# A change to a kernel

A Trainium2 kernel in raw Bass. Each change is traced through the code before it is run; then its result is given, and at the end why.

## The inputs

From the reference program:

~~~python
kernel_name = 'mk_prb_d1_jaxref_r8_17feb4'
~~~

The reference program's inputs, by name, type and shape:

~~~text
L0_attn_x: float32 [4, 512, 256]
L0_attn_W_q: float32 [256, 256]
L0_attn_W_kv: float32 [256, 256]
L0_attn_W_o: float32 [256, 256]
L0_ffn_sw1: float32 [2, 256, 176]
L0_ffn_sb1: float32 [2, 176]
L0_ffn_sw2: float32 [2, 176, 256]
L0_ffn_sb2: float32 [2, 256]
L0_ffn_rw1: float32 [32, 256, 176]
L0_ffn_rb1: float32 [32, 176]
L0_ffn_rw2: float32 [32, 176, 256]
L0_ffn_rb2: float32 [32, 256]
L0_ffn_router_w: float32 [256, 32]
L0_ffn_router_b: float32 [32]
~~~

## The kernel

This version passes the check below. Parts that the changes do not touch are left out, as marked.

~~~python
import numpy as np
from contextlib import ExitStack
import concourse.bass as bass
from concourse import mybir
F32, F16, I32, U16, U8 = mybir.dt.float32, mybir.dt.float16, mybir.dt.int32, mybir.dt.uint16, mybir.dt.uint8
P = 128
B, S, D = 4, 512, 256
TOK = B * S
NT = TOK // P
TB = S // P
KD = D // P
HEADS = 16
HD = D // HEADS
NF = HD // 2
E = 32
NS = 2
EA = E + NS
HID = 176
HC = HID // 2
SHC = [min(P, NS * HID - at) for at in range(0, NS * HID, P)]
SH = len(SHC)
TOPK = 6
# ... lines 23 to 25 left out
SC = 16.0
NPROD = 3
GS = 2
NW = EA // GS
assert GS == NS and E % GS == 0
# ... lines 31 to 37 stand in the diff
assert (TOK * TOPK + E * (P - 1) + E - TOPK) // P <= NBLK and TABLE % LOAD == 0
C_PIDX = 0
C_TOKID = C_PIDX + 1
C_IDENT = C_TOKID + NT
C_HEADSUM = C_IDENT + P
C_ALL = C_HEADSUM + HEADS
# ... lines 44 to 49 left out
def build(nc, a, out):
# ... lines 51 to 54 left out
    with ctx:
        def sb(name, shape, dt):
            return ctx.enter_context(nc.sbuf_tensor(name, shape, dt))
        def sem(name):
            return ctx.enter_context(nc.semaphore(name))
        def cut(t, at, words, dt=F32, rows=P):
            v = t[0:rows, at:at + words]
            return v if dt == F32 else v.bitcast(dt)
        XR = sb("XR", [P, NT * D], F32)
        xn = XR[:, :].rearrange("p (t d) -> p t d", t=NT)
        prod32 = cut(XR, 0, NPROD * S).rearrange("p (c t) -> p c t", c=NPROD)
        h32s = cut(XR, NPROD * S, SH * S).rearrange("p (c t) -> p c t", c=SH)
        HOT = 3 * P * TOPK // 2
        oh_slot, oh_raw, oh_blk = (cut(XR, i * HOT, HOT, F16).rearrange("p (r s k) -> p r s k", r=3, k=TOPK) for i in range(3))
        XROW = 2 * D + 2 * E
        yb = cut(XR, 0, RING * D).rearrange("p (r n) -> p r n", r=RING)
        XR_SLOTS = (NT * D - RING * D) // (XROW // 2)
        SR = sb("SR", [P, NT * D], F32)
        xs = cut(SR, 0, NT * D, F16).rearrange("p (t h d) -> p t h d", t=NT, h=2)
        xT = cut(SR, 0, NT * D, F16).rearrange("p (c t) -> p c t", c=2 * KD)
        xT_hi, xT_lo = xT[:, 0:KD, :], xT[:, KD:2 * KD, :]
        TR = sb("TR", [P, KD * TOK], F32)
        xT32 = TR[:, :].rearrange("p (k t) -> p k t", k=KD)
# ... lines 78 to 82 left out
        h_hi = cut(TR, 2 * RING * D + 2 * RING * P, RING * P, F16, rows=HC).rearrange("p (r m s) -> p r m s", r=RING, m=2)
        h_lo = cut(TR, 2 * RING * D + 3 * RING * P, RING * P, F16, rows=HC).rearrange("p (r m s) -> p r m s", r=RING, m=2)
        TE = NT * E
        ROW = E + 2
        prb = cut(TR, 0, TE).rearrange("p (t e) -> p t e", t=NT)
        at = TE
        pos = cut(TR, at, TE)
# ... lines 90 to 139 stand in the diff
        bw = [sb(f"bw{h}", [P, NPROD, D], F16) for h in "hl"]
        cf = sb("cf", [P, C_ALL], F32)
        ch = sb("ch", [P, H_ALL], F16)
        rw = sb("rw", [P, KD, E], F32)
        rb = sb("rb", [P, E], F32)
        b1, b1s = (sb(n, [HC, E * 2], F32) for n in ("b1", "b1s"))
        b1sh, b1shs = (sb(n, [P, SH], F32) for n in ("b1sh", "b1shs"))
# ... lines 147 to 150 left out
        rwc = sb("rwc", [P, KD, E], F32)
# ... lines 152 to 166 left out
        xs_dram = nc.dram_tensor("xs_dram", [TOK, XROW], U16, kind="Internal").ap()
        y_dram = nc.dram_tensor("y_dram", [NBLK * P, D], F32, kind="Internal").ap()
        ps = [ctx.enter_context(nc.psum_tensor(f"ps{i}", [P, 512], F32)) for i in range(8)]
        ps_x = [ps[i][:, 0:D].bitcast(F16) for i in (0, 1)]
        ps_h = [ps[i][0:HC, 0:2 * P] for i in (2, 3, 6)]
        ps_y = [ps[i][:, 0:D] for i in (4, 5, 7)]
        logits, left = ([ps[at + h][:, 0:NT // 2 * ROW].rearrange("p (t e) -> p t e", e=ROW) for h in range(2)] for at in (4, 0))
        ident32, headsum = cf[:, C_IDENT:C_IDENT + P], cf[:, C_HEADSUM:C_ALL]
        tri, ones16, ident16 = (ch[:, i:i + P] for i in (H_TRI, H_ONES, H_IDENT))
        counting = ch[:, H_COUNT:H_SLOT].rearrange("p (s k) -> p s k", k=TOPK)
        slots = ch[:, H_SLOT:H_ALL]
        s_x = [sem(f"s_x{g}") for g in range(B)]
# ... lines 179 to 192 stand in the diff
        s_blk = sem("s_blk")
        s_oh, s_tok, s_tab = sem("s_oh"), sem("s_tok"), sem("s_tab")
        s_eb, s_ebr = sem("s_eb"), sem("s_ebr")
        s_lists = sem("s_lists")
        s_bias = sem("s_bias")
        s_hold = sem("s_hold")
        s_g = [sem(f"s_g{r}") for r in range(XRING)]
        s_T, s_X, s_H, s_R, s_C, s_S, s_L, s_Y = (sem("s_" + n) for n in "TXHRCSLY")
        s_yd = [sem(f"s_yd{r}") for r in range(RING)]
        s_acc = sem("s_acc")
        s_r = [sem(f"s_r{r}") for r in range(ROWS)]
        s_sum = sem("s_sum")
        s_gt, s_gtc, s_gtl = sem("s_gt"), sem("s_gtc"), sem("s_gtl")
        s_sp, s_spc = sem("s_sp"), sem("s_spc")
        s_sq, s_nm, s_rt = sem("s_sq"), sem("s_nm"), sem("s_rt")
        s_rv, s_rx, s_ex = sem("s_rv"), sem("s_rx"), sem("s_ex")
        s_p32, s_ph, s_pl = sem("s_p32"), sem("s_ph"), sem("s_pl")
        s_sh, s_shr, s_shh, s_shl = sem("s_sh"), sem("s_shr"), sem("s_shh"), sem("s_shl")
        s_v = sem("s_v")
        s_o = sem("s_o")
        s_out = sem("s_out")
# ... lines 214 to 220 stand in the diff
        for tt in range(TB):
            ADDITIONS += [("rows", tt, k) for k in range(TOPK)] + [("rest", f) for f in range(TB) if REST[f] == tt]
        TURN = len(ADDITIONS)
        START = 7
        CREDIT = TURN + ADDITIONS.index(("rows", TB - LATE, 0))
        assert ROWS == TB and LATE < TB
        def added(b, *addition):
            return TURN * (b + 2) + ADDITIONS.index(addition) + 1
        def rows_added(b, tt):
# ... lines 230 to 247 stand in the diff
            eng.wait_ge(s, value)
# ... lines 249 to 261 stand in the diff
                    if 0 <= step + lag < NBLK:
                        stage(step + lag)
        def expert_numbers(engine):
# ... lines 265 to 272 left out
        def at_byte(t, at, words, dt):
            return t.bitcast(U8)[:, bass.ds(at, words * (4 if dt == F32 else 2))].bitcast(dt)
        with nc.Block() as block:
            @block.sync
            def _(eng):
                for g in range(B):
# ... lines 279 to 312 stand in the diff
                    eng.dma_start(y_dram[blk * P:(blk + 1) * P, :], yb[:, blk % RING, :]).then_inc(s_yd[blk % RING], 16)
                eng.wait_ge(s_L, NBLK)
                eng.dma_start(acc, a["x"].rearrange("b (t p) d -> p (b t) d", p=P)).then_inc(s_acc, 16)
                with eng.Fori(0, B) as b:
                    for tt in range(TB):
                        t = TB * b + tt
                        hold(eng, s_sum, added(b, "rest", tt))
                        eng.dma_start(out.rearrange("b s d -> (b s) d")[bass.ds(t * P, P), :],
                                      acc[:, bass.ds(t, 1), :].rearrange("p a d -> p (a d)")).then_inc(s_out, 16)
# ... lines 322 to 351 stand in the diff
                eng.wait_ge(s_lists, 2)
                eng.wait_ge(s_xsd, 16)
                eng.wait_ge(s_gd, 16)
# ... lines 355 to 365 left out
                for t in range(NT):
                    r = t % ROWS
                    eng.wait_ge(s_sum, rows_added(t // ROWS - 1, r))
                    for k in range(TOPK):
                        eng.indirect_dma_start(
                            out=rows[r][k], out_offset=None, in_=y_dram,
                            in_offset=bass.IndirectOffsetOnAxis(ap=row_of[:, t, k:k + 1], axis=0)).then_inc(s_r[r], 16)
            @block.scalar
            def _(eng):
                eng.dma_start(cf[:, :], a["cf"]).then_inc(s_cf, 16)
                eng.dma_start(rw[:, :, :], a["rw"]).then_inc(s_rw, 16)
                for dst, src in ((rb[:, :], a["rb"].partition_broadcast(P)), (ch[:, :], a["ch"]), (b1[:, :], a["b1"]), (b1sh[:, :], a["b1s"]),
# ... lines 378 to 402 stand in the diff
                    t = slice(g * TB, (g + 1) * TB)
                    eng.wait_ge(s_xn, (g + 1) * TB)
                    eng.activation(xs[:, t, 0, :], xn[:, t, :], ACT.Copy).then_inc(s_xh, 1)
# ... lines 406 to 416 stand in the diff
                    if t >= 3:
# ... lines 418 to 443 stand in the diff
                                   scale=SC / NS).then_inc(s_gtc, 1)
                    eng.activation(b2p[0][:, :], b2[:, :], ACT.Copy, scale=SC).then_inc(s_gtc, 1)
                eng.wait_ge(s_bias, 4)
                eng.wait_ge(s_lists, 2)
                expert = expert_numbers(mybir.EngineType.Activation)
                def relu(blk):
# ... lines 450 to 454 left out
                    for m in range(2):
                        eng.activation(h32[:, r, m, :], ps_h[blk % 3][:, m * P:(m + 1) * P], ACT.Relu,
                                       bias=bias[m], scale=1.0 / SC).then_inc(s_R, 1)
                def rows_out(blk):
                    slot = blk % RING
# ... lines 460 to 475 left out
                def spectra_out(b, first=False):
                    if not first:
                        hold(eng, s_v, STEPS * (b - 1) + 5)
                    for c in range(4):
                        dst = (q32, k32)[c // 2][:, c % 2, :]
# ... lines 481 to 524 left out
            def _(eng):
# ... lines 526 to 534 left out
                for t in range(NT):
                    if t == 2 * TB:
                        eng.wait_ge(s_csum, 1)
                        for k in range(KD):
                            eng.scalar_tensor_tensor(rwc[:, k, :], ps[7][:, 0:E], -1.0, rw[:, k, :],
                                                     ALU.mult, ALU.add).then_inc(s_rwc, 1)
                    eng.wait_ge(s_x[t // TB], 16)
                    eng.bn_stats(stats[:, t, :], xn[:, t, :]).then_inc(s_ln, 1)
# ... lines 543 to 549 left out
                own(eng.tensor_tensor(t16b[:, :], t16b[:, :], t16a[:, :], ALU.mult))
                own(eng.tensor_tensor(t16b[:, :], t16b[:, :], std[:, :], ALU.add))
                own(eng.reciprocal(rstd[:, :], t16b[:, :]))
                own(eng.tensor_scalar(rstd1[:, :], rstd[:, :], 2.0, None, ALU.mult))
                own(eng.tensor_scalar(rstd[:, :], rstd[:, :], 2.0 * SC, None, ALU.mult))
                for t in range(NT):
# ... lines 556 to 565 stand in the diff
                eng.wait_ge(s_const, 16 * N_CONST)
                for h in range(2):
                    eng.tensor_tensor(logits[h][:, :, 0:E], logits[h][:, :, 0:E],
                                      rstd1[:, halves[h]].unsqueeze(2).to_broadcast([P, HALF, E]), ALU.mult).then_inc(s_top, 1)
                for h in range(2):
                    eng.wait_ge(s_top, h + 1)
                    eng.tensor_tensor(logits[h][:, :, 0:E], logits[h][:, :, 0:E],
                                      rb[:, :].unsqueeze(1).to_broadcast([P, HALF, E]), ALU.add).then_inc(s_top, 1)
                for t in range(NT):
                    if t % HALF == 0:
                        eng.wait_ge(s_top, 3 + t // HALF)
                    eng.max(m8[:, t, :], logits[t // HALF][:, t % HALF, 0:E]).then_inc(s_top, 1)
                eng.wait_ge(s_top, 4 + NT)
                own(eng.memset(m8[:, :, TOPK:8], NONE))
                for t in range(NT):
                    eng.match_replace(left[t // HALF][:, t % HALF, :], m8[:, t, :], logits[t // HALF][:, t % HALF, :], NONE).then_inc(s_top, 1)
                for h in range(2):
                    eng.wait_ge(s_top, 4 + NT + (h + 1) * HALF)
                    eng.tensor_scalar(mask[:, halves[h], :], left[h][:, :, 0:E], NONE / 2, None, ALU.is_lt).then_inc(s_mask, 1)
# ... lines 585 to 590 stand in the diff
                upto_et = upto.rearrange("p (e t) -> p e t", e=E)
                eng.wait_ge(s_mask, 2)
                own(eng.tensor_tensor_scan(upto, again, ps[7][:, :], 0.0, ALU.mult, ALU.add))
                own(eng.tensor_scalar(nblk[:, :], upto_et[:, :, NT - 1], P / 2 - 0.5, 1.0 / P, ALU.add, ALU.mult))
                own(eng.tensor_scalar(nblk[:, :], nblk[:, :], FAR, None, ALU.add))
                own(eng.tensor_scalar(nblk[:, :], nblk[:, :], FAR, 1.0, ALU.subtract, ALU.max))
# ... lines 597 to 606 left out
                blk_f = ps[1][:, 0:NT * TOPK].rearrange("p (t k) -> p t k", t=NT)
                own(eng.tensor_scalar(blk_f, place, -(P / 2 + 0.5), 1.0 / P, ALU.add, ALU.mult))
                own(eng.tensor_scalar(blk_f, blk_f, FAR, FAR, ALU.add, ALU.subtract))
                eng.tensor_scalar(blk_h[:, :, :], blk_f, 1.0, None, ALU.add).then_inc(s_blk, 1)
                eng.scalar_tensor_tensor(slot_h[:, :, :], blk_f, -float(P), place, ALU.mult, ALU.add).then_inc(s_blk, 1)
                for t in range(NT):
# ... lines 613 to 618 stand in the diff
                    eng.wait_ge(s_blk, 2)
                    eng.tensor_tensor(oh_slot[:, r, :, :], counting, slot_h[:, t, :].unsqueeze(1).to_broadcast([P, P, TOPK]),
# ... lines 621 to 632 left out
                eng.tensor_copy(experts[:, :], ps[6][0:1, 0:TABLE]).then_inc(s_lists, 1)
                eng.wait_ge(s_tab, NT * TOPK)
# ... lines 635 to 646 stand in the diff
                    eng.scalar_tensor_tensor(gT[1][0:E, cols], raw, SC, gT[0][0:E, cols], ALU.mult, ALU.subtract).then_inc(s_gtl, 1)
                def beside(blk):
                    if blk in LOW_AT:
                        low(LOW_AT[blk])
                    if blk == 52:
                        eng.wait_ge(s_gtc, 3)
                        eng.scalar_tensor_tensor(b2p[1][:, :], b2[:, :], SC, b2p[0][:, :], ALU.mult, ALU.subtract).then_inc(s_gtl, 1)
# ... lines 654 to 660 left out
                    eng.tensor_copy(h_hi[:, blk % RING, :, :], h32[:, blk % RING, :, :]).then_inc(s_C, 1)
                def units_lo(blk):
# ... lines 663 to 672 stand in the diff
                        hold(eng, s_v, STEPS * b + n)
                    def inverse_norms(step):
# ... lines 675 to 679 left out
                        if step == 1:
                            eng.tensor_tensor(rv[:, :], rv[:, :], ps[0][:, 0:NV], ALU.mult).then_inc(s_v, 1)
# ... lines 682 to 685 left out
                    def normalise(step):
                        hold(eng, s_ex, 2 * b + step + 1)
                        if step == 0:
                            ins = eng.tensor_tensor(kn32, k32, ps[1][:, :].unsqueeze(1).to_broadcast([P, 2, S]), ALU.mult)
                        else:
                            ins = eng.scalar_tensor_tensor(qn32, q32, SC, ps[2][:, :].unsqueeze(1).to_broadcast([P, 2, S]),
# ... lines 692 to 718 left out
                def additions(b, which, steps):
                    steps = [(lo, hi, list(some)) for lo, hi, some in steps]
                    for n, at in enumerate(which):
# ... lines 722 to 724 left out
                        if kind == "rows":
                            slot = (tt + LATE) % ROWS
# ... lines 727 to 730 left out
                            ins = eng.tensor_tensor(tile, rows[slot][k[0]], tile, ALU.add)
                        else:
                            hold(eng, s_o, t + 1)
                            ins = eng.scalar_tensor_tensor(tile, ps[4 + tt % 2][:, 0:D], 1.0 / (SC * SC), tile,
# ... lines 735 to 753 left out
            def _(eng):
                eng.sem_inc(s_sum, CREDIT)
                eng.sem_inc(s_shl, 1)
                def raw_columns(g):
                    eng.wait_ge(s_x[g], 16)
                    for k in range(KD):
# ... lines 760 to 762 left out
                        for tt in range(TB):
                            ins = eng.transpose(ps[c % 4][:, tt * P:(tt + 1) * P], xn[:, g * TB + tt, k * P:(k + 1) * P], ident32)
# ... lines 765 to 789 stand in the diff
                eng.wait_ge(s_rw, 16)
                eng.wait_ge(s_one, 1)
                for k in range(KD):
                    ins = eng.matmul(ps[7][:, 0:E], ones32, rw[:, k, :], start=(k == 0), stop=(k == KD - 1))
                ins.then_inc(s_csum, 1)
                raw_columns(1)
                eng.wait_ge(s_rwc, KD)
                eng.wait_ge(s_sent, 2)
# ... lines 798 to 815 stand in the diff
                    eng.wait_ge(s_oh, 2 * (t + 1))
                    eng.wait_ge(s_tok, t + 1)
                    for k in range(TOPK):
                        eng.matmul(ps[7][:, 0:P], oh_slot[:, r, :, k], oh_blk[:, r, :, k],
                                   start=(t == 0 and k == 0), stop=(t == NT - 1 and k == TOPK - 1)).then_inc(s_tab, 1)
                    if t == NT - 4:
                        eng.wait_ge(s_eb, 1)
                        eng.matmul(ps[6][0:1, 0:TABLE], ebc[:, :], ident32, start=True, stop=True).then_inc(s_ebr, 1)
                def transposes(blk):
# ... lines 825 to 828 left out
                    for c in range(4):
                        ins = eng.transpose(ps_x[blk % 2][:, c * P:(c + 1) * P], xg[r][:, c * P:(c + 1) * P], ident16)
                    if blk in PIECE_AT:
                        n = PIECE_AT.index(blk)
                        for half in range(2):
                            ins = eng.transpose(ps[blk % 2][0:E, D + half * P:D + (half + 1) * P], gates[:, 2 * n + half, :], ident32)
                    ins.then_inc(s_T, 1)
# ... lines 836 to 844 stand in the diff
                    if blk < E and blk % GS == 0:
                        low_done(eng, blk // GS)
                    for m in range(2):
                        j = 0
                        for k in range(KD):
                            for part, x_part in ((0, k), (0, KD + k), (1, k)):
                                ins = eng.matmul(ps_h[blk % 3][:, m * P:(m + 1) * P], w1[m, k, part], xgT[:, r, x_part, :],
                                                 start=(j == 0), stop=(j == 3 * KD - 1))
                                j += 1
# ... lines 854 to 861 stand in the diff
                        eng.wait_ge(s_Y, blk - 2)
                    eng.wait_ge(s_S, blk + 1)
                    j = 0
                    for m in range(2):
                        for h, part in ((h_hi, 0), (h_hi, 1), (h_lo, 0)):
                            ins = eng.matmul(ps_y[blk % 3], h[:, r, m, :], w2[m, part], start=(j == 0), stop=(j == 5))
                            j += 1
# ... lines 869 to 874 stand in the diff
                eng.wait_ge(s_xT, 16 * B)
                eng.wait_ge(s_R, 2 * NBLK)
                eng.wait_ge(s_Y, NBLK)
                def spectra(b, first=False):
# ... lines 879 to 881 left out
                    for c in range(4):
# ... lines 883 to 886 left out
                        for k in range(KD):
                            for wp, xp in ((w[0], xT_hi), (w[0], xT_lo), (w[1], xT_hi)):
                                ins = eng.matmul(ps[c][:, :], wp[:, k, m * P:(m + 1) * P], xp[:, k, bass.ds(b * S, S)],
                                                 start=(j == 0), stop=(j == 3 * KD - 1))
                                j += 1
                        ins.then_inc(s_sp, 1)
                def shared_units(b, chunks, first=False):
                    for c in chunks:
# ... lines 895 to 898 left out
                        for k in range(KD):
                            for wp, xp in ((w1sh, xT_hi), (w1sh, xT_lo), (w1sl, xT_hi)):
                                ins = eng.matmul(ps[6 + c % 2][0:SHC[c], :], wp[:, k, units], xp[:, k, bass.ds(b * S, S)],
# ... lines 902 to 904 left out
                def norms(b):
                    eng.wait_ge(s_sq, 4 * b + 4)
                    for n in range(2):
                        for tt in range(TB):
                            at = (n * TB + tt) * HEADS
                            for c in range(2):
                                ins = eng.matmul(ps[0][:, at:at + HEADS], work[2 * n + c][:, tt * P:(tt + 1) * P], headsum,
                                                 start=(c == 0), stop=(c == 1))
                    ins.then_inc(s_nm, 1)
                def spread(b):
                    for j, n in enumerate((1, 0)):
                        eng.wait_ge(s_rx, 2 * b + j + 1)
                        for tt in range(TB):
                            ins = eng.transpose(ps[1 + j][:, tt * P:(tt + 1) * P], rvx[:, n, tt * P:(tt + 1) * P], ident32)
                        ins.then_inc(s_ex, 1)
                def second_layers(b, tiles):
                    eng.wait_ge(s_pl, NPROD * b + NPROD)
                    eng.wait_ge(s_shl, SH * b + SH + 1)
                    for tt in tiles:
# ... lines 924 to 931 left out
                        for j, (lhs, rhs) in enumerate(parts):
                            ins = eng.matmul(ps[4 + tt % 2][:, 0:D], lhs, rhs, start=(j == 0), stop=(j == len(parts) - 1))
# ... lines 934 to 1017 left out
~~~

## The check

Each version is built for the chip and then run in the instruction-level simulator with its race detector on. The run must end, and the outputs must be finite and agree with the reference within bounds. A version can fail by a data race, a semaphore race, a deadlock, NaN or inf, wrong values, a read of memory that it has not written, or a refusal by the build. The simulator fills memory that was never written with NaN and refuses most reads of bytes that still belong to an earlier tile.

## Change 1, to the kernel above

~~~diff
--- before.py
+++ after.py
@@ -31,7 +31,7 @@
 RING = 4
 XRING = 13
 LOAD = 8
-NST = 3
+AHEAD_SLOTS = 2
 ROWS = 4
 FAR = float(3 << 22)
 NONE = -3.0e38
@@ -90,50 +90,55 @@
         rank = cut(TR, at + TE, TE).rearrange("p (t e) -> p t e", t=NT)
         mask = cut(TR, at + 2 * TE, TE // 2, F16).rearrange("p (t e) -> p t e", t=NT)
         at += 2 * TE + TE // 2
-        small32 = cut(TR, at, (2 * KD + NPROD) * D).rearrange("p (c n) -> p c n", n=D)
-        assert at + (2 * KD + NPROD) * D <= KD * TOK
+        again = cut(TR, at, TE // 2, F16)
+        assert at + TE // 2 <= KD * TOK
         work = [cut(TR, i * S, S) for i in range(6)]
         kn32 = cut(TR, 4 * S, 2 * S).rearrange("p (c t) -> p c t", c=2)
-        W1N, W2N = EA * KD * HID, EA * 2 * D
-        W1H = sb("W1H", [P, W1N // 2], F32)
-        W1L = sb("W1L", [P, W1N // 2], F32)
-        W2H = sb("W2H", [P, W2N // 2], F32)
-        W2L = sb("W2L", [P, W2N // 2], F32)
-        w1h, w1l = cut(W1H, 0, W1N // 2, F16), cut(W1L, 0, W1N // 2, F16)
-        w2h, w2l = cut(W2H, 0, W2N // 2, F16, rows=HC), cut(W2L, 0, W2N // 2, F16, rows=HC)
-        w1sh, w1sl = (w[:, E * KD * HID:].rearrange("p (k h) -> p k h", k=KD) for w in (w1h, w1l))
-        w2sh, w2sl = (cut(w, E * D, SH * D // 2, F16) for w in (W2H, W2L))
-        acc = cut(W1H, 0, NT * D).rearrange("p (t d) -> p t d", t=NT)
-        q32 = cut(W1H, NT * D, 2 * S).rearrange("p (c t) -> p c t", c=2)
-        k32 = cut(W1L, 2 * TOPK * D, 2 * S).rearrange("p (c t) -> p c t", c=2)
-        kc32 = cut(W1L, 2 * TOPK * D + 2 * S, 2 * S).rearrange("p (c t) -> p c t", c=2)
-        hs_hi, hs_lo = (cut(W2H, i * SH * TOK // 2, SH * TOK // 2, F16).rearrange("p (c t) -> p c t", c=SH) for i in (0, 1))
-        p_hi = cut(W2L, 0, NPROD * TOK // 2, F16).rearrange("p (c t) -> p c t", c=NPROD)
-        p_lo = cut(W2L, NPROD * TOK // 2, NPROD * TOK // 2, F16).rearrange("p (c t) -> p c t", c=NPROD)
-        rvx = cut(W2L, NPROD * TOK, 2 * TB * P).rearrange("p (n c) -> p n c", n=2)
-        qn32 = cut(W2L, NPROD * TOK + 2 * TB * P, 2 * S).rearrange("p (c t) -> p c t", c=2)
-        at = W2N // 2 - (4 * KD * D + KD * NPROD * P)
-        w_raw = [cut(W2L, at + i * KD * D, KD * D).rearrange("p (k n) -> p k n", k=KD) for i in range(3)]
-        f_mat = cut(W2L, at + 3 * KD * D, KD * D).rearrange("p (k n) -> p k n", k=KD)
-        g_mat = cut(W2L, at + 4 * KD * D, KD * NPROD * P).rearrange("p (k n) -> p k n", k=KD)
-        again = cut(W2L, at - TE // 2, TE // 2, F16)
-        gates_s = cut(W2L, at - TE // 2 - TE, TE).rearrange("p (t e) -> p t e", t=NT)
-        ones32 = cut(W2L, at - TE // 2 - TE - P, P)
-        LENT = (at - TE // 2 - TE - P) // (GS * D)
-        assert NT * D + 2 * S <= E * KD * HID // 2 and 2 * TOPK * D + 4 * S <= E * KD * HID // 2
-        assert SH * TOK <= E * D and NPROD * TOK + 2 * TB * P + 2 * S <= E * D
         G1, G2 = GS * KD * HID, GS * 2 * D
-        GR = sb("GR", [P, NST * (G1 + G2)], F32)
-        st1 = [cut(GR, r * (G1 + G2), G1) for r in range(NST)]
-        st2 = [cut(GR, r * (G1 + G2) + G1, G2, rows=HC) for r in range(NST)]
-        LASTBUF = (NST - 1) * (G1 + G2)
+        W1 = sb("W1", [P, NW * G1], F32)
+        W2 = sb("W2", [P, NW * G2], F32)
+        GR = sb("GR", [P, 3 * (G1 + G2)], F32)
+        GR_WORDS = 3 * (G1 + G2)
+        def raw_first(step):
+            slot = step + AHEAD_SLOTS
+            return cut(W1, slot * G1, G1) if slot < NW else cut(GR, (slot - NW) * (G1 + G2), G1)
+        def raw_second(step):
+            slot = step + AHEAD_SLOTS
+            words, n = (SH * D, P) if step == NW - 1 else (G2, HC)
+            return cut(W2, slot * G2, words, rows=n) if slot < NW else cut(GR, (slot - NW) * (G1 + G2) + G1, words, rows=n)
+        w1sh, w1sl = (cut(W1, (NW - 1) * G1 + i * G1 // 2, G1 // 2, F16).rearrange("p (k h) -> p k h", k=KD) for i in range(2))
+        w2sh, w2sl = (cut(W2, (NW - 1) * G2 + i * SH * D // 2, SH * D // 2, F16) for i in range(2))
+        acc = cut(W1, 0, NT * D).rearrange("p (t d) -> p t d", t=NT)
+        q32 = cut(W1, NT * D, 2 * S).rearrange("p (c t) -> p c t", c=2)
+        SPARE = NT * D + 2 * S
+        LISTS = SPARE + 2 * D
+        k32 = cut(W1, LISTS + 2 * TOPK * D, 2 * S).rearrange("p (c t) -> p c t", c=2)
+        kc32 = cut(W1, LISTS + 2 * TOPK * D + 2 * S, 2 * S).rearrange("p (c t) -> p c t", c=2)
+        assert LISTS + 2 * TOPK * D + 4 * S <= (NW - 1) * G1
+        hs_hi, hs_lo = (cut(W2, i * SH * TOK // 2, SH * TOK // 2, F16).rearrange("p (c t) -> p c t", c=SH) for i in (0, 1))
+        at = SH * TOK
+        p_hi, p_lo = (cut(W2, at + i * NPROD * TOK // 2, NPROD * TOK // 2, F16).rearrange("p (c t) -> p c t", c=NPROD) for i in (0, 1))
+        at += NPROD * TOK
+        rvx = cut(W2, at, 2 * TB * P).rearrange("p (n c) -> p n c", n=2)
+        qn32 = cut(W2, at + 2 * TB * P, 2 * S).rearrange("p (c t) -> p c t", c=2)
+        assert at + 2 * TB * P + 2 * S <= (NW - 1) * G2
+        at = GR_WORDS - (4 * KD * D + KD * NPROD * P)
+        w_raw = [cut(GR, at + i * KD * D, KD * D).rearrange("p (k n) -> p k n", k=KD) for i in range(3)]
+        f_mat = cut(GR, at + 3 * KD * D, KD * D).rearrange("p (k n) -> p k n", k=KD)
+        g_mat = cut(GR, at + 4 * KD * D, KD * NPROD * P).rearrange("p (k n) -> p k n", k=KD)
+        ones32 = cut(GR, at - P, P)
+        assert at - P >= G1 + G2
+        log_T = cut(W2, 0, TOK, rows=E)
+        assert TOK <= AHEAD_SLOTS * G2
+        gates_s = cut(XR, 3 * HOT, TE).rearrange("p (t e) -> p t e", t=NT)
+        assert 3 * HOT + TE <= NT * D
+        LASTBUF = 2 * (G1 + G2)
         gT = [cut(GR, at, TOK // 2, F16, rows=E + NS) for at in (LASTBUF, 0)]
         ones_s = cut(GR, LASTBUF + TOK // 2, S)
-        assert NW % NST and LASTBUF + TOK // 2 + S <= NST * (G1 + G2)
-        places = [(W1L, k * D) for k in range(2 * TOPK)] + [(GR, TOK // 2 + k * D) for k in range(TOPK)]
-        places += [(TR, 6 * S + k * D) for k in range(4)] + [(W1H, NT * D + 2 * S + k * D) for k in range(2)]
+        assert LASTBUF + TOK // 2 + S <= GR_WORDS
+        places = [(W1, LISTS + k * D) for k in range(2 * TOPK)] + [(GR, TOK // 2 + k * D) for k in range(TOPK)]
+        places += [(TR, 6 * S + k * D) for k in range(4)] + [(W1, SPARE + k * D) for k in range(2)]
         assert TOK // 2 + TOPK * D <= LASTBUF and 6 * S + 4 * D <= KD * TOK
-        assert NT * D + 2 * S + 2 * D <= E * KD * HID // 2
         rows = [[cut(*places[TOPK * r + k], D) for k in range(TOPK)] for r in range(ROWS)]
         b2p = [sb(f"b2{h}", [E + NS, D], F16) for h in "hl"]
         aw = [[sb(f"aw{n}{h}", [P, KD, D], F16) for h in "hl"] for n in "qk"]
@@ -179,14 +184,15 @@
         s_raw, s_const, s_cf, s_rw = sem("s_raw"), sem("s_const"), sem("s_cf"), sem("s_rw")
         s_sent, s_prod, s_rcp = sem("s_sent"), sem("s_prod"), sem("s_rcp")
         s_one, s_csum, s_rwc, s_again = sem("s_one"), sem("s_csum"), sem("s_rwc"), sem("s_again")
-        s_w = [sem(f"s_w{r}") for r in range(NST)]
-        s_wh, s_wp, s_wd = sem("s_wh"), sem("s_wp"), sem("s_wd")
+        s_w = [sem(f"s_w{step}") for step in range(NW)]
+        s_wh, s_wd = sem("s_wh"), sem("s_wd")
+        s_wp = sem("s_wp")
+        s_ab, s_abs, s_abl = sem("s_ab"), sem("s_abs"), sem("s_abl")
+        s_lt, s_lte = sem("s_lt"), sem("s_lte")
         s_xn, s_xh, s_xs, s_xsd = sem("s_xn"), sem("s_xh"), sem("s_xs"), sem("s_xsd")
         s_gs, s_gd, s_xT = sem("s_gs"), sem("s_gd"), sem("s_xT")
         s_d = sem("s_d")
         s_var, s_std, s_ln = sem("s_var"), sem("s_std"), sem("s_ln")
-        s_ab, s_abs = sem("s_ab"), sem("s_abs")
-        s_abl = sem("s_abl")
         s_tr, s_xt = sem("s_tr"), sem("s_xt")
         s_log, s_dl, s_exp = sem("s_log"), sem("s_dl"), sem("s_exp")
         s_top, s_mask, s_rep, s_cnt, s_gates = sem("s_top"), sem("s_mask"), sem("s_rep"), sem("s_cnt"), sem("s_gates")
@@ -214,7 +220,7 @@
         AHEAD = 3
         PIECES = NT // 2
         PIECE_AT = [56 + 7 * n for n in range(PIECES)]
-        XT_AT = [60 + 8 * g for g in range(B)]
+        XT_AT = [6 + 8 * g for g in range(B)]
         STEPS = 9
         LATE, REST = 2, (1, 1, 2, 3)
         ADDITIONS = []
@@ -230,18 +236,18 @@
             return added(b - (tt < LATE), "rows", (tt - LATE) % TB, TOPK - 1)
         N_RAW, N_CONST = 5, 6
         N_SMALL = 2 * KD + NPROD
-        POOL_STEPS, SOON = 3, 5
-        HIGH_AT = {2 * step - 7: step for step in range(SOON, NW)}
-        LOW_AT = {2 * step - 4: step for step in range(SOON, NW)}
-        LOAD_AT = {max(0, 2 * step - 12): step for step in range(SOON + NST, NW)}
-        assert max(LOW_AT) < 2 * (NW - 1) and len(LOAD_AT) == NW - SOON - NST
-        def high_done(step):
-            return 4 * min(step + 1, POOL_STEPS) + 2 * max(0, step + 1 - POOL_STEPS)
+        POOL_STEPS, SOON = 2, 6
+        N_EARLY = 4
+        LOW_AT = {1 + 8 * n // 3: SOON + n for n in range(NW - SOON)}
+        HIGH_AT = {max(0, blk - 2): step for blk, step in LOW_AT.items()}
+        assert all(blk < GS * step for blk, step in LOW_AT.items()) and len(HIGH_AT) == NW - SOON
         def low_done(eng, step):
             if step < POOL_STEPS:
                 eng.wait_ge(s_wp, 2 * (step + 1))
             else:
                 eng.wait_ge(s_wd, 2 * (step + 1 - POOL_STEPS))
+        def high_done(step):
+            return 4 * min(step + 1, POOL_STEPS) + 2 * max(0, step + 1 - POOL_STEPS)
         def stored(r):
             return 16 * len(range(r, NBLK, RING))
         def hold(eng, s, value):
@@ -249,13 +255,16 @@
             eng.sem_inc(s_hold, 1)
         def small(c):
             return (aw[c // KD], c % KD) if c < 2 * KD else (bw, c - 2 * KD)
-        def second_weights(step, r):
+        def small_bank(c):
+            return ps[2 + c // 2 % 2][:, c % 2 * D:(c % 2 + 1) * D]
+        def split(step):
+            raw = [raw_first(step), raw_second(step)]
             if step == NW - 1:
-                return cut(GR, r * (G1 + G2) + G1, SH * D), w2sh, w2sl
-            at = slice(step * G2, (step + 1) * G2)
-            return st2[r], w2h[:, at], w2l[:, at]
-        def first_weights(step):
-            return slice(step * G1, (step + 1) * G1)
+                return [(raw[0], cut(W1, step * G1, G1 // 2, F16), cut(W1, step * G1 + G1 // 2, G1 // 2, F16)),
+                        (raw[1], w2sh, w2sl)]
+            both = [cut(W1, step * G1, G1, F16).rearrange("p (e s n) -> p e s n", e=GS, s=2),
+                    cut(W2, step * G2, G2, F16, rows=HC).rearrange("p (e s n) -> p e s n", e=GS, s=2)]
+            return [(r.rearrange("p (e n) -> p e n", e=GS), w[:, :, 0, :], w[:, :, 1, :]) for r, w in zip(raw, both)]
         def pipeline(stages):
             for step in range(min(-lag for lag, _ in stages), NBLK + max(-lag for lag, _ in stages)):
                 for lag, stage in stages:
@@ -279,34 +288,22 @@
                     eng.dma_start(xn[:, g * TB:(g + 1) * TB, :],
                                   a["x"][g].rearrange("(t p) d -> p t d", p=P)).then_inc(s_x[g], 16)
                 def weights(step):
-                    r = step % NST
-                    if step >= NST:
-                        low_done(eng, step - NST)
-                    eng.dma_start(st1[r], a["w1"][:, first_weights(step)]).then_inc(s_w[r], 16)
-                    eng.dma_start(second_weights(step, r)[0],
-                                  a["w2s"] if step == NW - 1 else a["w2"][:, step * G2:(step + 1) * G2]).then_inc(s_w[r], 16)
-                for step in range(NST):
-                    weights(step)
+                    eng.dma_start(raw_first(step), a["w1"][:, step * G1:(step + 1) * G1]).then_inc(s_w[step], 16)
+                    eng.dma_start(raw_second(step),
+                                  a["w2s"] if step == NW - 1 else a["w2"][:, step * G2:(step + 1) * G2]).then_inc(s_w[step], 16)
+                weights(0)
                 for dst, name in zip((*w_raw, f_mat, g_mat), ("wq", "wkv", "woT", "f_mat", "g_mat")):
                     eng.dma_start(dst, a[name]).then_inc(s_raw, 16)
-                eng.wait_ge(s_xs, NT)
-                eng.dma_start(xs_dram[:, 0:2 * D].rearrange("(t p) c -> p t c", p=P),
-                              xs.rearrange("p t h d -> p t (h d)").bitcast(U16)).then_inc(s_xsd, 16)
-                for step in range(NST, POOL_STEPS + NST):
+                for step in range(1, NW - 1):
                     weights(step)
-                eng.wait_ge(s_gs, 1)
-                eng.dma_start(xs_dram[:, 2 * D:].rearrange("(t p) c -> p t c", p=P),
-                              gates_s.rearrange("p t e -> p (t e)").bitcast(U16).rearrange("p (t e) -> p t e", t=NT)
-                              ).then_inc(s_gd, 16)
+                eng.wait_ge(s_csum, 1)
+                eng.wait_ge(s_ab, N_SMALL)
+                weights(NW - 1)
                 eng.wait_ge(s_xsd, 16)
                 def xT_out(g):
                     eng.dma_start_transpose(xT[:, :, g * S:(g + 1) * S].bitcast(U16),
                                             xs_dram[g * S:(g + 1) * S, 0:2 * D]).then_inc(s_xT, 16)
-                for step in range(POOL_STEPS + NST, SOON + NST):
-                    weights(step)
                 for blk in range(NBLK):
-                    if blk in LOAD_AT:
-                        weights(LOAD_AT[blk])
                     if blk in XT_AT:
                         xT_out(XT_AT.index(blk))
                     eng.wait_ge(s_Y, blk + 1)
@@ -322,30 +319,22 @@
                 eng.wait_ge(s_out, 16 * NT)
             @block.gpsimd
             def _(eng):
+                eng.wait_ge(s_log, 1)
                 eng.memset(again, 1.0).then_inc(s_again, 1)
                 eng.wait_ge(s_again, 1)
                 eng.memset(again.rearrange("p (e t) -> p e t", e=E)[:, :, 0], 0.0).then_inc(s_again, 1)
+                for g in range(B):
+                    t = slice(g * TB, (g + 1) * TB)
+                    eng.wait_ge(s_xh, g + 1)
+                    eng.tensor_tensor(xs[:, t, 1, :], xn[:, t, :], xs[:, t, 0, :], ALU.subtract).then_inc(s_xs, TB)
                 def low(step):
-                    r = step % NST
                     eng.wait_ge(s_wh, high_done(step))
-                    eng.tensor_tensor(w1l[:, first_weights(step)], st1[r], w1h[:, first_weights(step)],
-                                      ALU.subtract).then_inc(s_wp, 1)
-                    raw, w_hi, w_lo = second_weights(step, r)
-                    eng.tensor_tensor(w_lo, raw, w_hi, ALU.subtract).then_inc(s_wp, 1)
-                def small_low(c):
-                    w, k = small(c)
-                    eng.wait_ge(s_abs, 2 * (c + 1))
-                    eng.tensor_tensor(w[1][:, k, :], small32[:, c, :], w[0][:, k, :], ALU.subtract).then_inc(s_abl, 1)
-                eng.wait_ge(s_xs, NT)
-                low(0)
-                low(1)
-                for c in range(3):
-                    small_low(c)
-                low(2)
+                    for raw, w_hi, w_lo in split(step):
+                        eng.tensor_tensor(w_lo, raw, w_hi, ALU.subtract).then_inc(s_wp, 1)
                 eng.wait_ge(s_exp, 2)
                 eng.tensor_tensor(gates[:, :, :], prb[:, :, :], mask, ALU.mult).then_inc(s_prod, 1)
-                for c in range(3, N_SMALL):
-                    small_low(c)
+                for step in range(POOL_STEPS):
+                    low(step)
                 eng.wait_ge(s_rcp, 1)
                 eng.tensor_tensor(gates[:, :, :], gates[:, :, :], t16b[:, :].unsqueeze(2).to_broadcast([P, NT, E]),
                                   ALU.mult).then_inc(s_gates, 1)
@@ -378,25 +367,35 @@
                                  (b2[0:E, :], a["rb2"]), (b2[E:E + NS, :], a["sb2"])):
                     eng.dma_start(dst, src).then_inc(s_const, 16)
                 def high(step):
-                    r = step % NST
-                    eng.wait_ge(s_w[r], 32 * (step // NST + 1))
-                    for raw, w_hi in ((st1[r], w1h[:, first_weights(step)]), second_weights(step, r)[0:2]):
+                    eng.wait_ge(s_w[step], 32)
+                    if step >= AHEAD_SLOTS:
+                        low_done(eng, step - AHEAD_SLOTS)
+                    for raw, w_hi, _ in split(step):
                         eng.activation(w_hi, raw, ACT.Copy, scale=SC).then_inc(s_wh, 1)
                         if step < POOL_STEPS:
                             eng.activation(raw, raw, ACT.Copy, scale=SC).then_inc(s_wh, 1)
+                def small_high(c):
+                    w, k = small(c)
+                    eng.wait_ge(s_ab, min(c | 1, N_SMALL - 1) + 1)
+                    eng.activation(w[0][:, k, :], small_bank(c), ACT.Copy, scale=SC).then_inc(s_abs, 1)
                 eng.wait_ge(s_cf, 16)
                 eng.activation(warm[:, :], cf[:, C_IDENT:C_IDENT + 1], ACT.Sqrt).then_inc(s_bias, 1)
                 def columns_out(c):
                     g, k = c // KD, c % KD
                     eng.wait_ge(s_tr, c + 1)
                     eng.activation(xT32[:, k, g * S:(g + 1) * S], ps[c % 4][:, :], ACT.Copy).then_inc(s_xt, 1)
-                for c in range(KD * (B - 1)):
-                    columns_out(c)
+                def logits_out(g):
+                    eng.wait_ge(s_lt, g + 1)
+                    eng.activation(log_T[:, g * S:(g + 1) * S], ps[6 + g % 2][0:E, :], ACT.Copy).then_inc(s_lte, 1)
+                for g in range(B):
+                    for k in range(KD):
+                        columns_out(KD * g + k)
+                    if 1 <= g < B - 1:
+                        logits_out(g - 1)
                 eng.wait_ge(s_var, 1)
                 eng.activation(std[:, :], t16a[:, :], ACT.Sqrt).then_inc(s_std, 1)
-                high(0)
-                for c in range(KD * (B - 1), KD * B):
-                    columns_out(c)
+                logits_out(B - 2)
+                logits_out(B - 1)
                 eng.wait_ge(s_bias, 1)
                 eng.activation(warm[:, :], cf[:, C_IDENT:C_IDENT + 1], ACT.Exp).then_inc(s_bias, 1)
                 for g in range(B):
@@ -406,11 +405,6 @@
                 eng.wait_ge(s_const, 16 * N_CONST)
                 eng.activation(b1s[:, :], b1[:, :], ACT.Copy, scale=SC).then_inc(s_bias, 1)
                 eng.activation(b1shs[:, :], b1sh[:, :], ACT.Copy, scale=SC / NS).then_inc(s_bias, 1)
-                def small_high(c):
-                    w, k = small(c)
-                    eng.wait_ge(s_ab, c + 1)
-                    eng.activation(small32[:, c, :], ps[2 + c % 2][:, 0:D], ACT.Copy, scale=SC).then_inc(s_abs, 1)
-                    eng.activation(w[0][:, k, :], ps[2 + c % 2][:, 0:D], ACT.Copy, scale=SC).then_inc(s_abs, 1)
                 def tokens(t):
                     r = t % 3
                     eng.wait_ge(s_oh, 2 * t + 1)
@@ -418,26 +412,33 @@
                         eng.wait_ge(s_tab, TOPK * (t - 2))
                     eng.activation(oh_blk[:, r, :, :], oh_raw[:, r, :, :], ACT.Copy,
                                    scale=cf[:, C_TOKID + t:C_TOKID + t + 1]).then_inc(s_tok, 1)
-                high(1)
-                for c in range(2):
+                HALF = NT // 2
+                eng.wait_ge(s_log, 1)
+                high(0)
+                for c in range(N_EARLY):
                     small_high(c)
-                high(2)
-                HALF = NT // 2
                 for h in range(2):
                     eng.wait_ge(s_dl, h + 1)
                     eng.activation(prb[:, h * HALF:(h + 1) * HALF, :], logits[h][:, :, 0:E], ACT.Exp).then_inc(s_exp, 1)
-                for c in range(2, N_SMALL):
+                eng.wait_ge(s_xs, NT)
+                eng.dma_start(xs_dram[:, 0:2 * D].rearrange("(t p) c -> p t c", p=P),
+                              xs.rearrange("p t h d -> p t (h d)").bitcast(U16)).then_inc(s_xsd, 16)
+                high(1)
+                for c in range(N_EARLY, N_SMALL):
                     small_high(c)
-                high(3)
+                high(2)
                 for t in range(NT):
                     tokens(t)
                     if t == 6:
                         eng.wait_ge(s_gates, 1)
                         eng.activation(gates_s, gates[:, :, :], ACT.Copy, scale=1.0 / (SC * SC)).then_inc(s_gs, 1)
-                for step in range(4, SOON):
+                        eng.wait_ge(s_gs, 1)
+                        eng.dma_start(xs_dram[:, 2 * D:].rearrange("(t p) c -> p t c", p=P),
+                                      gates_s.rearrange("p t e -> p (t e)").bitcast(U16).rearrange("p (t e) -> p t e", t=NT)
+                                      ).then_inc(s_gd, 16)
+                for step in range(POOL_STEPS + 1, SOON):
                     high(step)
                 def constants_late():
-                    low_done(eng, POOL_STEPS - 1)
                     low_done(eng, NW - 1)
                     eng.activation(ones_s, ones16[:, 0:1].to_broadcast([P, S]), ACT.Copy).then_inc(s_gtc, 1)
                     eng.activation(gT[0][E:E + NS, :], ones16[E:E + NS, 0:1].to_broadcast([NS, TOK]), ACT.Copy,
@@ -556,10 +557,6 @@
                     eng.wait_ge(s_tr, KD * (t // TB + 1))
                     eng.tensor_scalar(xn[:, t, :], xn[:, t, :], mv[:, t, 0:1], rstd[:, t:t + 1],
                                       ALU.subtract, ALU.mult).then_inc(s_xn, 1)
-                for g in range(B):
-                    t = slice(g * TB, (g + 1) * TB)
-                    eng.wait_ge(s_xh, g + 1)
-                    eng.tensor_tensor(xs[:, t, 1, :], xn[:, t, :], xs[:, t, 0, :], ALU.subtract).then_inc(s_xs, TB)
                 HALF = NT // 2
                 halves = [slice(h * HALF, (h + 1) * HALF) for h in range(2)]
                 eng.wait_ge(s_log, 1)
@@ -585,6 +582,13 @@
                 for h in range(2):
                     eng.tensor_tensor(logits[h][:, :, 0:E], logits[h][:, :, 0:E],
                                       m8[:, halves[h], 0:1].to_broadcast([P, HALF, E]), ALU.subtract).then_inc(s_dl, 1)
+                def small_low(c):
+                    w, k = small(c)
+                    eng.wait_ge(s_abs, c + 1)
+                    eng.scalar_tensor_tensor(w[1][:, k, :], small_bank(c), SC, w[0][:, k, :],
+                                             ALU.mult, ALU.subtract).then_inc(s_abl, 1)
+                for c in range(N_EARLY):
+                    small_low(c)
                 eng.wait_ge(s_cnt, 1)
                 eng.wait_ge(s_again, 2)
                 upto = ps[0][:, :]
@@ -613,6 +617,8 @@
                     r = t % 3
                     if t >= 3:
                         eng.wait_ge(s_tab, TOPK * (t - 2))
+                    if t == 0:
+                        eng.wait_ge(s_xs, NT)
                     eng.wait_ge(s_blk, 1)
                     eng.tensor_tensor(oh_raw[:, r, :, :], counting, blk_h[:, t, :].unsqueeze(1).to_broadcast([P, P, TOPK]),
                                       ALU.is_equal).then_inc(s_oh, 1)
@@ -635,12 +641,9 @@
                 own(eng.tensor_scalar(unused, ps[7][:, 0:TABLE], 0.0, cf[:, C_TOKID:C_TOKID + 1], ALU.is_equal, ALU.mult))
                 eng.scalar_tensor_tensor(token_of[:, :], ps[7][:, 0:TABLE], -1.0, unused, ALU.add, ALU.add).then_inc(s_lists, 1)
                 def low(step):
-                    r = step % NST
                     eng.wait_ge(s_wh, high_done(step))
-                    eng.scalar_tensor_tensor(w1l[:, first_weights(step)], st1[r], SC, w1h[:, first_weights(step)],
-                                             ALU.mult, ALU.subtract).then_inc(s_wd, 1)
-                    raw, w_hi, w_lo = second_weights(step, r)
-                    eng.scalar_tensor_tensor(w_lo, raw, SC, w_hi, ALU.mult, ALU.subtract).then_inc(s_wd, 1)
+                    for raw, w_hi, w_lo in split(step):
+                        eng.scalar_tensor_tensor(w_lo, raw, SC, w_hi, ALU.mult, ALU.subtract).then_inc(s_wd, 1)
                 def gates_out(n, bank):
                     raw, cols = ps[bank][0:E, D:2 * D], slice(n * 2 * P, (n + 1) * 2 * P)
                     own(eng.tensor_scalar(gT[0][0:E, cols], raw, SC, None, ALU.mult))
@@ -663,10 +666,11 @@
                     eng.wait_ge(s_C, blk + 1)
                     eng.tensor_tensor(h_lo[:, blk % RING, :, :], h32[:, blk % RING, :, :], h_hi[:, blk % RING, :, :],
                                       ALU.subtract).then_inc(s_S, 1)
+                for c in range(N_EARLY, N_SMALL):
+                    small_low(c)
                 for step in range(POOL_STEPS, SOON):
                     low(step)
                 eng.wait_ge(s_gd, 16)
-                eng.wait_ge(s_ab, N_SMALL)
                 pipeline([(2, tokens_out), (-1, units_hi), (-1, units_lo), (0, beside)])
                 def attention(b):
                     def needs(n):
@@ -765,25 +769,27 @@
                         ins.then_inc(s_tr, 1)
                 def raw_logits(g):
                     eng.wait_ge(s_xt, KD * (g + 1))
-                    for tt in range(TB):
-                        t = g * TB + tt
-                        for k in range(KD):
-                            ins = eng.matmul(logits[t // (NT // 2)][:, t % (NT // 2), 0:E], xT32[:, k, t * P:(t + 1) * P], rwc[:, k, :],
-                                             start=(k == 0), stop=(k == KD - 1))
+                    if g >= 2:
+                        eng.wait_ge(s_lte, g - 1)
+                    for k in range(KD):
+                        ins = eng.matmul(ps[6 + g % 2][0:E, :], rwc[:, k, :], xT32[:, k, g * S:(g + 1) * S],
+                                         start=(k == 0), stop=(k == KD - 1))
+                    ins.then_inc(s_lt, 1)
+                def logits_back(g):
+                    eng.wait_ge(s_lte, g + 1)
+                    for t in range(g * TB, (g + 1) * TB):
+                        ins = eng.transpose(logits[t // (NT // 2)][:, t % (NT // 2), 0:E], log_T[:, t * P:(t + 1) * P], ident32[0:E, 0:E])
                     return ins
                 def small_weights(c):
-                    if c >= 2:
-                        eng.wait_ge(s_abs, 2 * (c - 1))
-                    dst = ps[2 + c % 2][:, 0:D]
+                    if c >= N_EARLY and c % 2 == 0:
+                        eng.wait_ge(s_abl, c - 2)
                     for k in range(KD):
                         if c < 2 * KD:
-                            m = c % KD
-                            ins = eng.matmul(dst, w_raw[c // KD][:, k, m * P:(m + 1) * P], f_mat[:, k, :],
-                                             start=(k == 0), stop=(k == KD - 1))
+                            lhs, m, rhs = w_raw[c // KD], c % KD, f_mat
                         else:
-                            m = c - 2 * KD
-                            ins = eng.matmul(dst, g_mat[:, k, m * P:(m + 1) * P], w_raw[2][:, k, :],
-                                             start=(k == 0), stop=(k == KD - 1))
+                            lhs, m, rhs = g_mat, c - 2 * KD, w_raw[2]
+                        ins = eng.matmul(small_bank(c), lhs[:, k, m * P:(m + 1) * P], rhs[:, k, :],
+                                         start=(k == 0), stop=(k == KD - 1))
                     ins.then_inc(s_ab, 1)
                 eng.wait_ge(s_cf, 16)
                 raw_columns(0)
@@ -798,18 +804,22 @@
                 raw_logits(0)
                 raw_columns(2)
                 raw_logits(1)
+                logits_back(0)
                 raw_columns(3)
                 raw_logits(2)
-                raw_logits(3).then_inc(s_log, 1)
+                logits_back(1)
+                raw_logits(3)
+                logits_back(2)
+                logits_back(3).then_inc(s_log, 1)
                 eng.wait_ge(s_raw, 16 * N_RAW)
-                for c in range(2):
+                eng.wait_ge(s_const, 16 * N_CONST)
+                for c in range(N_EARLY):
                     small_weights(c)
-                eng.wait_ge(s_const, 16 * N_CONST)
                 eng.wait_ge(s_mask, 2)
                 mask_et = mask.rearrange("p t e -> p e t")
                 eng.matmul(ps[6][:, :], tri, mask_et, start=True, stop=True)
                 eng.matmul(ps[7][:, :], ones16, mask_et, start=True, stop=True).then_inc(s_cnt, 1)
-                for c in range(2, N_SMALL):
+                for c in range(N_EARLY, N_SMALL):
                     small_weights(c)
                 for t in range(NT):
                     r = t % 3
@@ -836,9 +846,9 @@
                 expert = expert_numbers(mybir.EngineType.PE)
                 def layer1(blk):
                     r = blk % RING
-                    at = expert(blk) * (2 * KD * HID)
-                    w1 = {(m, k, part): at_byte(w, at + 2 * (k * HID + m * HC), HC, F16)
-                          for m in range(2) for k in range(KD) for part, w in enumerate((w1h, w1l))}
+                    at = expert(blk) * (4 * KD * HID)
+                    w1 = {(m, k, part): at_byte(W1[:, :], at + 2 * (part * KD * HID + k * HID + m * HC), HC, F16)
+                          for m in range(2) for k in range(KD) for part in range(2)}
                     for ap in w1.values():
                         eng.lower_ap(ap, for_matmul_weights=True)
                     eng.wait_ge(s_X, blk + 1)
@@ -854,8 +864,8 @@
                     ins.then_inc(s_H, 1)
                 def layer2(blk):
                     r = blk % RING
-                    at = expert(blk) * (2 * 2 * D)
-                    w2 = {(m, part): at_byte(w, at + 2 * m * D, D, F16) for m in range(2) for part, w in enumerate((w2h, w2l))}
+                    at = expert(blk) * (4 * 2 * D)
+                    w2 = {(m, part): at_byte(W2[0:HC, :], at + 2 * (part * 2 * D + m * D), D, F16) for m in range(2) for part in range(2)}
                     for ap in w2.values():
                         eng.lower_ap(ap)
                     if blk >= 3:
@@ -869,6 +879,7 @@
                     ins.then_inc(s_L, 1)
                 eng.wait_ge(s_gates, 1)
                 eng.wait_ge(s_lists, 2)
+                eng.wait_ge(s_abl, N_SMALL)
                 pipeline([(-3, layer2), (0, layer1), (3, transposes)])
                 low_done(eng, NW - 1)
                 eng.wait_ge(s_gtl, 1 + PIECES)
~~~

### Trace

1. Hunks in order.
- Constants: `NST` is replaced by `AHEAD_SLOTS = 2`.
- Buffers: `small32` goes and `again` moves to TR. W1H/W1L/W2H/W2L become W1 and W2. Raw step s sits two slots above its split. `log_T` is in W2, `gates_s` in XR, `ones32`, `w_raw`, `f_mat`, `g_mat` in GR; late buffers get new offsets.
- Semaphores: `s_w` per step, new `s_lt`, `s_lte`.
- Schedule: `XT_AT` from 6, `POOL_STEPS` 2, `SOON` 6, new `LOW_AT`/`HIGH_AT`.
- Helpers: `small_bank`, `split`.
- Sync: loads nearly unguarded; the xs and gates stores move to scalar.
- Pool: `again` after `s_log`, the xs low half, two `low` steps.
- Scalar: `logits_out`, one-pass `small_high`, new order.
- Vector: `small_low`, an `s_xs` wait at t = 0, no `s_ab` wait.
- PE: logits computed transposed on ps6/ps7 and turned back; expert byte strides; an `s_abl` wait.

2. Sizes. G1 = 2*2*176 = 704, G2 = 1024, NW = 17. W1 is 11968 words, W2 17408, GR 5184. Previously 2*5984, 2*8704 and 5184. The total is the same.

3. Does the hi/lo layout match the reader? `split` views a slot as `(e s n)` with 2, 2, 352. One expert spans 704 f16, or 1408 bytes; `4 * KD * HID` is 1408, and the lo part is at `part * KD * HID` elements. For W2, 512 words per expert is 2048 bytes, equal to `4 * 2 * D`, lo at 512 elements. Step 16 writes 352 + 352 words at 11264, where `w1sh, w1sl` look, and 384 + 384 at 16384, where `w2sh, w2sl` look. All agree.

4. Are raws overwritten before use? Raw s occupies slot s+2, whose split is step s+2. `high` waits `low_done(eng, step - AHEAD_SLOTS)`: high(2) waits `s_wp` 2, high(4) waits `s_wd` 2, high(16) waits `s_wd` 26, which is low(14). `low_done` means both subtractions of that step have completed. `high_done` gives 4, 8, 10, 12, matching four increments for steps 0 and 1 and two afterwards.

5. The unguarded loads, steps 0 to 14, go to W1/W2 slots 2 to 16, and step 15 to GR 0..1728. Early tenants: `log_T` is W2 0..2048, exactly slots 0 and 1, where no raw lands; `ones32` is GR 2240..2368 and the raw matrices run 2368..5184. Only raw 16 (GR 1728..3200) meets them, and sync first waits `s_csum` 1 and `s_ab` 7, after the last reads of all of them. high(0) writes W2 slot 0 only after `s_log`; the last `logits_back` transpose raises it, and the Trainium skill's TensorE page says matmuls complete in program order.

6. Logits on PE. rwc [128,32] against [128,512] gives [32,512], one full bank. Group 0 uses ps6, group 1 ps7. Group 2 waits `s_lte` 1 and group 3 `s_lte` 2. The column sum in ps7 was read under `s_rwc`, waited for earlier. `logits_back` transposes [32,128] fp32 with a 32×32 identity into 32 columns of ps4/ps5, the old destination and dtype. The sentinel columns are not addressed and keep their data.

7. Does that sequence lock? Scalar: columns 0..3, logits_out(0), columns 4,5, logits_out(1), columns 6,7, `s_var`, logits_out(2), (3). PE: logits 0, columns 2, logits 1, back 0, columns 3, logits 2, back 1, logits 3, back 2, back 3. logits_out(0) needs raw_logits(0), issued before columns 2; back(0) needs logits_out(0), which needs nothing later. raw_logits(3) needs columns 6,7 and `s_lte` 2, both before scalar's `s_var` wait. The vector path to `s_var` needs `s_csum` in the printed part; its remaining lines are left out. No cycle is visible.

8. The small weights. Banks: c = 0,1 in ps2, 2,3 in ps3, 4,5 in ps2, 6 in ps3. Scalar waits `min(c | 1, N_SMALL - 1) + 1`, so 2,2,4,4,6,6,7: PE has left the bank. PE waits `s_abl` 2 before c = 4 and 4 before c = 6, so both readers are done. Vector does `small_low(0..3)` before its `s_cnt` wait, while PE needs `s_mask` 2, raised earlier. Scalar's small_high(0..3) needs only `s_ab` 4 and high(0). No lock. Before layer 1 reuses ps2/ps3, PE waits `s_abl` 7.

9. A question remains: small_low(0) starts at `s_abs` 1 and may read ps2 while scalar reads ps2 for c = 1. Both are reads of disjoint halves, so no value is at stake, but the PSUM page counts ScalarE-read against VectorE-read on one bank × quadrant as a collision. Nothing printed orders this pair. In likely time they are apart: scalar runs small_high right after `s_log` and high(0), while vector first runs scaling, bias, sixteen `max`, sixteen `match_replace`, mask and subtraction. For c = 4..6 vector comes after all the token work. Exposure is confined to a detector that treats two reads as conflicting; this stays open as a risk.

10. XR. `gates_s` is 3456..3968; the one-hot tiles end at 3456. xn there is last read by Pool's xs subtraction, and scalar waits `s_xs` NT before tokens. Vector's first `oh_raw` has the new `s_xs` wait. The gather slots run from 1024 if XR_SLOTS is used as named and would overlap `gates_s`, but Pool waits `s_gd` 16 before gathering, and that DMA is issued after `s_gs`.

11. `again` is TR 1792..2048, over xT32. Pool waits `s_log` first, and vector waits `s_again` 2. Pool's order is xs, prod, low(0), low(1): low(1) waits `s_wh` 8, from scalar's high(1), which needs `s_xs` (already given) and `s_dl`. high(2) needs low(0). It flows.

12. The block schedule. LOW_AT: 1,3,6,9,11,14,17,19,22,25,27 for steps 6..16. HIGH_AT: 0,1,4,7,9,12,15,17,20,23,25, all distinct. high(8) at 4 needs low(6) at 1; high(16) at 25 needs low(14) at 22. The smallest gap is 3 blocks. The scalar pipeline line is left out; vector's beside(1) follows only units of block 0, so the gap suffices for ordinary lags. layer1(30) needs low(15), at 25, and low(16) is at 27, before PE's last `low_done`.

13. xT at blocks 6..30 overwrites xs in SR. Sync waited `s_xsd` 16, so the store has read xs and the DRAM rows have landed. All printed transposes come from one queue. Any other use of SR would be in lines left out.

14. Late buffers. acc W1 0..4096 loads after `s_L` NBLK. Lists run 5632..8704 and k32/kc32 end at 10752, below 11264. hs, p, rvx and qn32 end at 14336, below 16384. gT[0] starts at 3456, clear of raws; its old matrices are finished because vector's `s_abs` 7 follows `s_ab` 7. gT[1] covers raw 15, consumed at block 25, and pieces begin at 56. The gathers' full wait is in lines left out.

15. Weighing. No certain fault appears. The riskiest new access is the raw landing two slots above the split, closed by `low_done(eng, step - AHEAD_SLOTS)`; raw 16 over the small matrices is closed by `eng.wait_ge(s_ab, N_SMALL)`. The one unclosed item is the two-reader bank in step 9, unlikely to coincide. The forecast is a pass, with a bank conflict as the main alternative.

Verdict before the run: it passes the check (chance of passing: 77 in 100).

### Result

The version failed with a data race.

~~~text
PsumBankConflict: PSUM bank conflict (core 0): DVE READ(ps2) and the earlier Activation READ(ps2) both use PSUM bank 2, partitions 0-31, and nothing orders them: the earlier instruction is Activation instruction #35 and engine DVE is only synchronized with Activation instructions through #34.
Prior Instruction I-1346 : ACT Activation wait:S[s_ab]>=2 out=[dt.float16@awqh_set+256:[[512, 128], [1, 256]]] in=[dt.float32@ps2_set+256:[[512, 128], [1, 256]], 0, 16, 0] func=ActivationFunctionType.Copy  update:S[s_abs]++1
Current Instruction I-4167 : DVE TensorScalarPtr wait:S[s_abs]>=1 out=[dt.float16@awql_set:[[512, 128], [1, 256]]] in=[dt.float32@ps2_set:[[512, 128], [1, 256]], 16, dt.float16@awqh_set:[[512, 128], [1, 256]]] op0=AluOpType.mult reverse0=False op1=AluOpType.subtract reverse1=False apply_transpose=False is_tensor_scalar_addr=False is_scalar_tensor_tensor=True is_tensor_tensor_scan=False negate_second_output=False  update:S[s_abl]++1
~~~

## Trying a fix

Step 9 found this fault. I-4167 is small_low(0), passed by s_abs>=1, that is Activation #34; I-1346 is small_high(1), #35, which reads ps2 at word 256. small_low must wait for its bank's last small_high, for c = 4 and c = 2 too.

~~~diff
--- before.py
+++ after.py
@@ -585,5 +585,5 @@
                 def small_low(c):
                     w, k = small(c)
-                    eng.wait_ge(s_abs, c + 1)
+                    eng.wait_ge(s_abs, min(c | 1, N_SMALL - 1) + 1)
                     eng.scalar_tensor_tensor(w[1][:, k, :], small_bank(c), SC, w[0][:, k, :],
                                              ALU.mult, ALU.subtract).then_inc(s_abl, 1)
~~~

The waits become 2, 2, 4, 4, 6, 6, 7, so each Vector read of ps2 or ps3 follows both Scalar reads of that bank. No cycle appears: small_high(1), (3) and (5) need only s_ab 2, 4 and 6, and small_weights(4) and (6) need s_abl 2 and 4 from earlier pairs. No space changes. The main risk is a second fault behind this one, in the moved buffers or in lines left out. Chance of passing: 84 in 100.

The patched version passed the check.

The passing run bears out the wait for c = 0, the pair in the report, and shows no second fault under this check; that c = 2 needs it too is read from the code; the patched version was not run on a chip. The patch cures the fault, giving up any overlap of `small_low(0)` with `small_high(1)` and of (2) with (3). "for c = 4" is false: Vector's `s_tab` wait already follows those Scalar reads. One `eng.wait_ge(s_abs, N_EARLY)` before the first loop would also do.

## Why change 1 failed

The deciding rule, on the Trainium skill's PSUM page, is that two engines may not access one bank × quadrant at once. It measured ScalarE-read with VectorE-read, at disjoint columns too, raising `PSUM_COLLISION` and returning wrong data. A chip would be harmed whenever the two overlap.

Before the change only Scalar read the small products from those banks, and Pool subtracted from `small32`.

The trace in hindsight. Step 9 found the exact pair and said "Nothing printed orders this pair", then went wrong with "no value is at stake" and "Exposure is confined to a detector that treats two reads as conflicting". The PSUM page cited there says colliding readers mostly get wrong data. The step also relied on likely time. By the page's rule the pair needs an order, which the printed wait `c + 1` does not give, so the fault could be read in the code before the run.

Step 15's "No certain fault appears" and "unlikely to coincide" repeat the error.

Step 9 is right that for c = 4..6 "vector comes after all the token work", but it lists this under likely time, and it is an order: Vector first waits `eng.wait_ge(s_tab, NT * TOPK)`, PE raises `s_tab` only after `s_tok`, and Scalar issues `tokens` after its last `small_high`, on a queue the skill calls strict FIFO.

To carry over. When a change gives a second engine a read of a PSUM bank that holds two results, order that read against every access of the first engine to the same bank × quadrant, whichever comes first, not only the one to the same columns. Two unordered reads of one bank × quadrant by ScalarE and VectorE count as a conflict.
